# A change to a kernel

A Trainium2 kernel in raw Bass. Each change is traced through the code before it is run; then its result is given, and at the end why.

## The inputs

From the reference program:

~~~python
kernel_name = 'mk_prb_d1_jaxref_r8_5e9536'
~~~

The reference program's inputs, by name, type and shape:

~~~text
L0_attn_x: float32 [8, 512, 256]
L0_attn_W_cq: float32 [256, 128]
L0_attn_q_scale: float32 [128]
L0_attn_W_dq_nope: float32 [128, 2048]
L0_attn_W_dq_rope: float32 [128, 1024]
L0_attn_W_ckv: float32 [256, 64]
L0_attn_kv_scale: float32 [64]
L0_attn_W_dk_nope: float32 [64, 2048]
L0_attn_W_dv: float32 [64, 2048]
L0_attn_W_krope: float32 [256, 64]
L0_attn_W_o: float32 [2048, 256]
L0_ffn_gate_w: float32 [256, 32]
L0_ffn_wg: float32 [32, 256, 96]
L0_ffn_wu: float32 [32, 256, 96]
L0_ffn_wd: float32 [32, 96, 256]
L0_ffn_sg: float32 [256, 192]
L0_ffn_su: float32 [256, 192]
L0_ffn_sd: float32 [192, 256]
~~~

## The kernel

This version passes the check below. Parts that the changes do not touch are left out, as marked.

~~~python
from contextlib import ExitStack
import concourse.bass as bass
from concourse import mybir
F32 = mybir.dt.float32
F32R = mybir.dt.float32r
BF16 = mybir.dt.bfloat16
I32 = mybir.dt.int32
U8 = mybir.dt.uint8
ALU = mybir.AluOpType
ACT = mybir.ActivationFunctionType
AX = mybir.AxisListType
P = 128
B, S, H = 8, 512, 256
TT = S // P
KC = H // P
NH, NOPE, ROPE, VD = 16, 128, 64, 128
HALF = ROPE // 2
QR, KVR = 128, 64
NP_ = NH // 2
NE, FE, FSH, TOPK = 32, 96, 192, 6
HALFK = TOPK // 2
SC = -(-FSH // P)
NT = B * TT
HB = B // 2
GT = NT // 2
NTILE = NT * TOPK + NE
# ... lines 27 to 38 left out
Q_ORDER = [3, 2, 1, 0]
SWAP = [(i + 16) % 32 for i in range(32)]
def split(dve, act, hi, lo, src, hi_sem, hi_value, lo_sem, hi_inc=1):
    if act is not None:
        act.activation(hi, src, ACT.Copy).then_inc(hi_sem, hi_inc)
# ... lines 44 to 46 left out
def product3(pe, out, lhs, rhs, first, last, **kw):
    (lh, ll), (rh, rl) = lhs, rhs
    pe.matmul(out, lh, rh, start=first, stop=False, **kw)
    pe.matmul(out, lh, rl, start=False, stop=False, **kw)
    return pe.matmul(out, ll, rh, start=False, stop=last, **kw)
def build(nc, x, wc, wqr, nopeT, dkT, dvT, wo, qscale, kvscale, rope, route_row, tile_no, wgu, wd, sgu, sd, out):
    with ExitStack() as top:
        def sem(name):
            return top.enter_context(nc.semaphore(name))
# ... lines 56 to 68 left out
        def sb(name, shape, dt=F32):
            return top.enter_context(nc.sbuf_tensor(name, shape, dt))
# ... lines 71 to 74 left out
        ident = sb("ident", [P, P])
        owner = sb("owner", [2, P], U8)
        mask = sb("mask_add", [P, S])
        done = HeadsDone(sem)
        weights = ExpertWeights(nc, top, sem)
        owner_stored = sem("owner_stored")
        ps = top.enter_context(nc.psum_tensor("ps", [P, 8, 512], F32))
        with ExitStack() as ctx:
            attention(nc, ctx, sem, x, wc, wqr, nopeT, dkT, dvT, wo, qscale, kvscale, rope, route_row, tile_no, sgu, sd,
                      xn_dram, base_dram, nqt_dram, nkv_dram, kt_dram, wq_dram, wvo_dram, rope_dram, sorted_x, tile_expert,
                      comb, slot_of, slot_top, slot_no, ident, owner, owner_stored, mask, done, ps, weights, wgu, wd)
        with ExitStack() as ctx:
            last = LastHeads(nc, ctx, sem)
            experts(nc, sem, last, rope_dram, nqt_dram, kt_dram, nkv_dram, wq_dram, wvo_dram, done,
                    wgu, wd, sorted_x, sorted_y, ident, ps, weights)
            heads_last(nc, ctx, sem, last, mask, nqt_dram, nkv_dram, base_dram, sorted_y,
                       slot_no, ident, done, ps, out, weights)
def attention(nc, ctx, sem, x, wc, wqr, nopeT, dkT, dvT, wo, qscale, kvscale, rope, route_row, tile_no, sgu, sd,
              xn_dram, base_dram, nqt_dram, nkv_dram, kt_dram, wq_dram, wvo_dram, rope_dram, sorted_x, tile_expert,
# ... lines 94 to 99 stand in the diff
    rope_t = sb("rope_t", [P, 2, S])
    minus_half = sb("minus_half", [P, 2 * TT])
    nqt = [sb(f"f_nqt{i}", [P, 2, S], F32R) for i in range(2)]
    nkv = [sb(f"f_nkv{i}", [P, TT, KVR]) for i in range(2)]
    x_res = sb("f_x_res", [P, TT, H])
# ... lines 105 to 109 left out
    sd_sb = latents(nc.sbuf_tensor("sd_sb", [P, SC, H], F32))
    XBUF = 3
    x_in = [latents(nc.sbuf_tensor(f"x_in{i}", [P, TT, H], F32)) for i in range(XBUF)]
# ... lines 113 to 122 left out
    loaded = sem("weights_loaded")
# ... lines 124 to 131 left out
    with ExitStack() as pctx:
# ... lines 133 to 144 left out
        with nc.Block() as block:
            @block.sync
            def _(sp):
# ... lines 148 to 153 left out
                sp.dma_start(wc_sb[:], wc).then_inc(loaded, 16)
                sp.dma_start(rope_sb[:], rope).then_inc(table_loaded, 16)
                for chunk, at, first, n in ((0, 0, 0, P), (1, 0, FSH, P), (2, 0, P, FSH - P), (2, FSH - P, FSH + P, FSH - P)):
                    sp.dma_start(sgu_sb[:, :, chunk, at:at + n], sgu[:, :, first:first + n]).then_inc(loaded, 16)
                sp.dma_start(sd_sb[:, 0, :], sd[:, 0, :]).then_inc(loaded, 16)
                sp.dma_start(sd_sb[FSH - P:P, 1, :], sd[0:FSH - P, 1, :]).then_inc(loaded, 16)
                sp.dma_start(kvs_bc[:], kvscale.rearrange("(a r) -> a r", a=1).to_broadcast([P, KVR]))\
                  .then_inc(loaded, 16)
                sp.dma_start(route_c[:], route_row.to_broadcast([P, NSTEP + NE * NE])).then_inc(loaded, 16)
                sp.dma_start(tile_c[:], tile_no).then_inc(loaded, 16)
# ... lines 164 to 169 left out
                sp.wait_ge(loaded, 10 * 16)
                sp.wait_ge(table_loaded, 16)
            @block.gpsimd
            def _(pool):
                pool.memset(ident[:], 0.0).then_inc(consts_ready, 1)
                pool.memset(mask[:], 0.0).then_inc(consts_ready, 1)
# ... lines 176 to 213 left out
            def _(dve):
# ... lines 215 to 217 left out
                for h in range(2):
                    for a in range(2):
                        dve.tensor_scalar(by_quad[:, :, h, :, a, :], halves[:, :, h, a, :, :], qs[:, 0:1], SCALE,
                                          ALU.mult, ALU.mult).then_inc(prep_dve, 1)
                dve.wait_ge(absorbed, 1)
                dve.tensor_scalar(wq_f[:, :, 0, :].rearrange("p n (h r) -> p n h r", h=2),
                                  absorbed_ps.rearrange("p (n h) r -> p n h r", h=2), qs[:, 0:1], SCALE,
                                  ALU.mult, ALU.mult).then_inc(prep_dve, 1)
                dve.wait_ge(prep_dve, 5)
                split(dve, None, wq_s[0][:], wq_s[1][:], wq_f[:], prep_hi, 1, prep_lo)
                dve.wait_ge(absorbed, 2)
                split(dve, None, wvo_s[0][:], wvo_s[1][:], wvo_ps, prep_hi, 2, prep_lo)
# ... lines 230 to 233 left out
                    for h in range(2):
                        for a in range(2):
                            dve.tensor_copy(to[:, :, h, :, a, :], of[:, :, a, :, :]).then_inc(table_spread, 1)
    with lctx:
# ... lines 238 to 244 stand in the diff
            xn_dram, base_dram, nqt_dram, nkv_dram, kt_dram, tile_expert, zeros, zero_part, zeros_stored, EARLY,
            route_c, tile_c, earlier, every, slot_of, slot_top, slot_no, owner, owner_stored, f_nqt, f_nkv, x_res, done, weights):
    def sb(name, shape, dt=F32):
        return ctx.enter_context(nc.sbuf_tensor(name, shape, dt))
    room_a, room_b, room_c = weights.rooms()
# ... lines 250 to 254 left out
    xn = room_b.sb("xn", [P, TT, H])
    xnt = [room_a.sb(f"xnt{i}", [P, KC, S]) for i in range(2)]
    hidden = room_a.sb("sh_hidden", [P, SC, S])
    at = room_a.sb("sh_at", [P, SC, S])
# ... lines 259 to 269 left out
    nkv = room_c.sb("nkv_out", [P, TT, KVR])
    nqt = room_b.sb("nqt_out", [P, 2, S], F32R)
# ... lines 272 to 280 left out
    mask = sb("mask", [P, NT, NE], BF16)
# ... lines 282 to 324 left out
    with nc.Block() as block:
        @block.sync
        def _(sp):
# ... lines 328 to 335 left out
            def store_latents(i):
                sp.wait_ge(nq_lo, i + 1)
                sp.dma_start(nqt_dram[i], nqt[:].bitcast(F32)).then_inc(nq_stored, 16)
# ... lines 339 to 341 left out
            def body(i, j):
# ... lines 343 to 354 left out
                sp.dma_start(nkv_dram[i], nkv[:]).then_inc(nkv_stored, 16)
# ... lines 356 to 361 left out
            for i in range(2):
                sp.dma_start(f_nqt[i][:].bitcast(F32), nqt_dram[0]).then_inc(done.nqt_loaded[i], 16)
            for i in range(2):
                sp.dma_start(f_nkv[i][:], nkv_dram[0]).then_inc(done.nkv_loaded[i], 16)
            sp.dma_start(x_res[:], base_t[0]).then_inc(done.xres_loaded, 16)
# ... lines 367 to 524 left out
        def _(dve):
# ... lines 526 to 561 left out
            def latents(i):
# ... lines 563 to 574 left out
                for a in range(2):
                    part = slice(a * HALF, (a + 1) * HALF)
# ... lines 577 to 642 left out
            def routes():
                steps = [0]
                def chain(ins):
                    steps[0] += 1
                    ins.then_inc(route_chain, 1)
                    dve.wait_ge(route_chain, steps[0])
# ... lines 649 to 687 left out
    def sb(self, name, shape, dt=F32):
        size = 4
        for n in shape[1:]:
            size *= n
        assert self.at + size <= self.end, name
        tensor = self.nc.alloc_sbuf_tensor_at(name, shape, dt, offset=self.at)
        self.at += size
        return tensor
class ExpertWeights:
    CHUNKS = 8
    EACH = NE // CHUNKS
# ... lines 699 to 701 left out
    def __init__(self, nc, ctx, sem):
        size = KC * self.UP + self.DOWN
        ctx.enter_context(nc.sbuf_tensor("expert_region", [P, size // 4], F32))
        self.nc, self.size = nc, size
        self.start = nc.sbuf_base - size
        whole = Room(nc, self.start, size)
# ... lines 708 to 723 left out
    def load_chunk(self, sp, n, wgu, wd):
        part = slice(n * self.EACH, (n + 1) * self.EACH)
        for kc in range(KC):
            sp.dma_start(self.wgu[kc][:, part, :], wgu[:, kc, part, :]).then_inc(self.chunk_loaded[n], 16)
        sp.dma_start(self.wd[:, part, :], wd[:, part, :]).then_inc(self.chunk_loaded[n], 16)
# ... lines 729 to 735 left out
class HeadsDone:
    def __init__(self, sem):
        self.nqt_loaded = [sem(f"nqt_loaded{i}") for i in range(2)]
        self.nkv_loaded = [sem(f"nkv_loaded{i}") for i in range(2)]
        self.xres_loaded = sem("xres_loaded")
        self.q_ready, self.q_abs, self.q_rope, self.q_done = sem("q_ready"), sem("q_abs"), sem("q_rope"), sem("q_done")
        self.q_turned, self.norms_turned, self.norms_copied = sem("q_turned"), sem("norms_turned"), sem("norms_copied")
        self.s_ready, self.max_ready, self.exp_done = sem("s_ready"), sem("max_ready"), sem("exp_done")
        self.rinv_ready, self.spread_ready = sem("rinv_ready"), sem("spread_ready")
# ... lines 745 to 751 stand in the diff
        return ctx.enter_context(nc.sbuf_tensor(name, shape, dt))
    room_a, room_b, room_c = weights.rooms()
# ... lines 754 to 760 stand in the diff
    carrier = sb("f_carrier", [P, ROWS])
    qa = room_c.sb("f_qa", [P, S])
    qb = sb("f_qb", [P, S])
    qt = [[room_b.sb(f"f_qt{i}{j}", [P, S]) for j in range(2)] for i in range(2)]
# ... lines 765 to 767 left out
    spread = sb("f_spread", [P, 2, TT, 2, KVR])
    one = sb("f_one", [P, 1])
    prob = room_a.sb("f_prob", [P, 2, TT, S])
    pt = room_b.sb("f_pt", [P, 2, PT_W])
    norms = room_c.sb("f_norms", [P, S])
    lat = room_c.sb("f_lat", [P, 2, S])
    lat_s = [room_c.sb("f_lat_hi", [P, NP_, S], F32R), sb("f_lat_lo", [P, NP_, S], F32R)]
    q_ps = [ps[:, 0, :], ps[:, 1, :]]
# ... lines 776 to 780 left out
    nqt_loaded, nkv_loaded, xres_loaded = done.nqt_loaded, done.nkv_loaded, done.xres_loaded
    q_ready, q_abs, q_rope, q_done = done.q_ready, done.q_abs, done.q_rope, done.q_done
    q_turned, norms_turned, norms_copied = done.q_turned, done.norms_turned, done.norms_copied
# ... lines 784 to 827 left out
    with nc.Block() as block:
        @block.sync
        def _(sp):
# ... lines 831 to 833 left out
            def during(b):
                sp.wait_ge(q_ready, 2 * (NP_ * b + QUART))
                sp.dma_start(nqt[0][:].bitcast(F32), nqt_dram[b + 1]).then_inc(nqt_loaded[0], 16)
                sp.wait_ge(pv_ready, NP_ * b + QUART)
                sp.dma_start(nkv[0][:], nkv_dram[b + 1]).then_inc(nkv_loaded[0], 16)
                sp.wait_ge(q_ready, 2 * (NP_ * b + NP_))
                sp.dma_start(nqt[1][:].bitcast(F32), nqt_dram[b + 1]).then_inc(nqt_loaded[1], 16)
                sp.wait_ge(res_added, 4 * b + 2)
                sp.dma_start(x_res[:], base_t[b + 1]).then_inc(xres_loaded, 16)
                sp.wait_ge(pv_ready, NP_ * b + NP_)
                sp.dma_start(nkv[1][:], nkv_dram[b + 1]).then_inc(nkv_loaded[1], 16)
                sp.wait_ge(res_added, 4 * b + 4)
                sp.dma_start(base_dram[bass.ds(TT * b, TT)].rearrange("t p h -> p t h"), res[:]).then_inc(res_stored, 16)
# ... lines 847 to 850 left out
            for k in range(2):
                sp.dma_start(wq_dram[k], wq_s[k][:].bitcast(F32)).then_inc(kept, 16)
                sp.dma_start(wvo_dram[k], wvo_s[k][:].bitcast(F32)).then_inc(kept, 16)
            sp.dma_start(rope_dram, rope_t[:]).then_inc(kept, 16)
# ... lines 855 to 863 left out
            sp.dma_start(base_dram[TT * (HB - 1):TT * HB].rearrange("t p h -> p t h"), res[:]).then_inc(res_stored, 16)
# ... lines 865 to 904 left out
        def _(pe):
            def queries(b, p, after_piece=None):
                if not (b == 0 and p == 0):
                    pe.wait_ge(q_abs, NH * b + 2 * p)
                    pe.wait_ge(q_rope, NP_ * b + p)
                if NP_ * b + p > 2:
                    pe.wait_ge(norms_copied, NP_ * b + p - 2)
                if p % QUART == 0:
                    pe.wait_ge(nqt_loaded[p // QUART], 16 * b + 16)
                for part in range(2):
                    if part == 1 and after_piece is not None:
                        pe.wait_ge(res_added, after_piece)
                    product3(pe, q_ps[part], [w[:, p, part, :] for w in wq_s],
                             [nqt[p // QUART][:, i, :] for i in range(2)], True, True).then_inc(q_ready, 1)
# ... lines 919 to 998 left out
        def _(act):
            def queries_latent(b, p):
                act.wait_ge(q_ready, 2 * (NP_ * b + p) + 1)
                for i in range(2):
                    act.activation(qt[p % 2][i][0:KVR, :], q_ps[0][i * KVR:(i + 1) * KVR, :], ACT.Copy).then_inc(q_abs, 1)
            def exps(b, g, k):
                qt = Q_ORDER[k]
# ... lines 1006 to 1010 left out
            def turned(b, g):
                act.wait_ge(pt_ready, NH * b + g + 1)
                act.activation(pt[:, g % 2, 512:PT_W], pt_ps[:, 512:PT_W], ACT.Copy).then_inc(pt_act, 1)
            def copy_norms(b, p):
                act.wait_ge(norms_turned, NP_ * b + p + 1)
                act.wait_ge(lat_normed, NP_ * b + p)
                act.activation(norms[:], norms_ps, ACT.Copy).then_inc(norms_copied, 1)
            def latent_hi(b, q):
                act.wait_ge(lat_normed, NP_ * b + q + 1)
                act.activation(lat_s[0][:, q, :], lat[:, q % 2, :], ACT.Copy).then_inc(lat_hi, 1)
            def step(bt, g):
                p, par = divmod(g, 2)
                nxt = bt.next_pair(p)
                if g < NH and par == 0:
# ... lines 1025 to 1027 left out
                    act.dma_start(xn_row[t % ROWS][:, 0:H], xn_dram[t]).then_inc(row_loaded[t % ROWS], 16)
# ... lines 1029 to 1049 left out
        def _(dve):
            def queries_rope(b, p):
                dve.wait_ge(q_ready, 2 * (NP_ * b + p) + 2)
                dve.stream_shuffle(qb[:], q_ps[1], SWAP)
                dve.tensor_tensor(qa[:], q_ps[1], rope_t[:, 0, :], ALU.mult).then_inc(q_rope, 1)
                dve.wait_ge(q_rope, NP_ * b + p + 1)
                dve.tensor_tensor(qb[:], qb[:], rope_t[:, 1, :], ALU.mult).then_inc(q_done, 1)
            def queries_sum(b, p, i):
                dve.wait_ge(q_done, NP_ * b + p + 1)
                rows = slice(i * ROPE, (i + 1) * ROPE)
                dve.tensor_tensor(qt[p % 2][i][KVR:P, :], qa[rows, :], qb[rows, :], ALU.add).then_inc(q_turned, 1)
            def maxima(b, g, k):
                qt = Q_ORDER[k]
# ... lines 1063 to 1067 left out
                dve.tensor_tensor_reduce(prob[:, i, qt, 0:w], s_ps[k % 2][:, 0:w], mask[:, S - w:S], -1.0, -MASKED,
                                         ALU.add, ALU.min, negmax[:, i, qt:qt + 1]).then_inc(max_ready, 1)
# ... lines 1070 to 1075 left out
            def latent_norm(b, p):
# ... lines 1077 to 1080 left out
                dve.tensor_tensor(lat[:, p % 2, :], o_ps, norms[:], ALU.mult).then_inc(lat_normed, 1)
            def residual(b, rnd, tp):
# ... lines 1083 to 1090 left out
                dve.tensor_tensor(tiles, acc_ps, base, ALU.add).then_inc(res_added, 1)
# ... lines 1092 to 1127 left out
            queries_rope(0, 0)
            queries_sum(0, 0, 0)
# ... lines 1130 to 1132 left out
def heads_last(nc, ctx, sem, last, mask, nqt_dram, nkv_dram, base_dram, sorted_y,
               slot_no, ident, done, ps, out, weights):
    def sb(name, shape, dt=F32):
        return ctx.enter_context(nc.sbuf_tensor(name, shape, dt))
    room = weights.whole()
    QUART = NP_ // 2
    NSUM = 4
    GROUP = NH // 2
    res = room.sb("l_res", [P, TT, H])
# ... lines 1142 to 1150 stand in the diff
    spread = sb("l_spread", [P, 2, TT, 2, KVR])
    prob = room.sb("l_prob", [P, 2, TT, S])
    pt = room.sb("l_pt", [P, 2, PT_W])
    norms = room.sb("l_norms", [P, S])
    lat = room.sb("l_lat", [P, 2, S])
    lat_s = [room.sb("l_lat_hi", [P, NP_, S], F32R), room.sb("l_lat_lo", [P, NP_, S], F32R)]
    q_ps = [ps[:, 0, :], ps[:, 1, :]]
    s_ps = [ps[:, 2, :], ps[:, 3, :]]
    norms_ps = ps[:, 0, :]
    pt_ps = ps[:, 4:7, :].rearrange("p b n -> p (b n)")
    o_ps = ps[:, 7, :]
    acc_ps = ps[:, 1, :].rearrange("p (t n) -> p t n", t=2)
    nqt_loaded, nkv_loaded = done.nqt_loaded, done.nkv_loaded
    q_ready, q_abs, q_rope, q_done = done.q_ready, done.q_abs, done.q_rope, done.q_done
    q_turned, norms_turned, norms_copied = done.q_turned, done.norms_turned, done.norms_copied
# ... lines 1166 to 1171 left out
    base_loaded = [sem(f"sums_base{i}") for i in range(NSUM)]
    sums_stored = [sem(f"sums_stored{i}") for i in range(NSUM)]
# ... lines 1174 to 1177 left out
    class Batches:
# ... lines 1179 to 1188 left out
        def group(self, g):
            n, step = divmod(NH * (self.now - HB) + g, GROUP)
            return (n, step) if 0 <= n < len(GROUPS) else (None, step)
# ... lines 1192 to 1214 left out
    with nc.Block() as block:
        @block.sync
        def _(sp):
            def store_out(b):
                sp.wait_ge(res_added, 4 * b + 4)
                sp.dma_start(out_t[b], res[:]).then_inc(res_stored, 16)
            def during(b):
                sp.wait_ge(q_ready, 2 * (NP_ * b + QUART))
                sp.dma_start(nqt[0][:].bitcast(F32), nqt_dram[b + 1]).then_inc(nqt_loaded[0], 16)
                sp.wait_ge(pv_ready, NP_ * b + QUART)
                sp.dma_start(nkv[0][:], nkv_dram[b + 1]).then_inc(nkv_loaded[0], 16)
                sp.wait_ge(q_ready, 2 * (NP_ * b + NP_))
                sp.dma_start(nqt[1][:].bitcast(F32), nqt_dram[b + 1]).then_inc(nqt_loaded[1], 16)
                sp.wait_ge(pv_ready, NP_ * b + NP_)
                sp.dma_start(nkv[1][:], nkv_dram[b + 1]).then_inc(nkv_loaded[1], 16)
# ... lines 1230 to 1234 left out
            for buf in range(1, NSUM, 2):
                sp.wait_ge(sums_stored[buf], 16 * (len(GROUPS) // NSUM))
        @block.gpsimd
        def _(pool):
            def gather(n, m):
                k, t = divmod(m, TT)
                chain = gathered[n % 2][t]
                if k == 0 and t == 0:
                    pool.wait_ge(base_loaded[n % NSUM], 16 * (n // NSUM) + 16)
                if n >= 2 or k > 0:
                    pool.wait_ge(chain, 16 * (TOPK * (n // 2) + k))
                pool.indirect_dma_start(sums[n % NSUM][:, t, :], None, sorted_y,
                                        bass.IndirectOffsetOnAxis(ap=slot_no[:, TT * GROUPS[n] + t, k:k + 1], axis=0),
                                        compute_op=ALU.add).then_inc(chain, 16)
            def step(bt, g):
                n, at = bt.group(g)
# ... lines 1251 to 1256 stand in the diff
            def queries(b, p, after_piece=None):
                if not (b == 0 and p == 0):
                    pe.wait_ge(q_abs, NH * b + 2 * p)
                    pe.wait_ge(q_rope, NP_ * b + p)
                if NP_ * b + p > 2:
# ... lines 1262 to 1269 stand in the diff
                    product3(pe, q_ps[part], [w[:, p, part, :] for w in wq_s],
                             [nqt[p // QUART][:, i, :] for i in range(2)], True, True).then_inc(q_ready, 1)
            def scores(b, g, k):
                n = Q_ORDER[k]
                if k == 0:
                    pe.wait_ge(q_turned, NH * b + g + 1)
                    pe.wait_ge(q_abs, NH * b + g + 1)
# ... lines 1277 to 1279 left out
                mm = pe.matmul(s_ps[k % 2][:, 0:w], qt[g // 2 % 2][g % 2][:, n * P:w], kt[b - HB][:, 0:w], start=True, stop=True)
                mm.then_inc(s_ready, 1)
            def turn_norms(b, p):
                pe.wait_ge(q_abs, min(NH * b + 2 * p + 6, NH * B))
# ... lines 1284 to 1323 left out
            def step(bt, g):
                p, par = divmod(g, 2)
                todo = bt.piece(g)
                if todo:
                    def read():
                        pe.wait_ge(q_rope, NP_ * bt.now + p + 1)
# ... lines 1330 to 1332 left out
                if par == 0 and bt.next_pair(p):
                    queries(*bt.next_pair(p), 4 * todo[0] + 2 * todo[1] + todo[2] + 1 if todo else None)
# ... lines 1335 to 1338 left out
                    turn_norms(b, h // 2)
                    values(b, h // 2)
                if g < NH:
                    scores(bt.now, g, 2)
                if bt.back(g, 1):
# ... lines 1344 to 1350 stand in the diff
        @block.scalar
        def _(act):
            def load_base(n):
                if n >= NSUM and n % 2 == 1:
                    act.wait_ge(sums_stored[n % NSUM], 16 * (n // NSUM))
                if n >= NSUM and n % 2 == 0:
                    act.wait_ge(res_added, 4 * GROUPS[n - NSUM] + 2)
                act.dma_start(sums[n % NSUM][:], base_t[GROUPS[n]]).then_inc(base_loaded[n % NSUM], 16)
            def store_sums(n):
                for t in range(TT):
                    act.wait_ge(gathered[1][t], 16 * TOPK * (n // 2 + 1))
                act.dma_start(out_t[GROUPS[n]], sums[n % NSUM][:]).then_inc(sums_stored[n % NSUM], 16)
            def queries_latent(b, p):
                act.wait_ge(q_ready, 2 * (NP_ * b + p) + 1)
                for i in range(2):
                    act.activation(qt[p % 2][i][0:KVR, :], q_ps[0][i * KVR:(i + 1) * KVR, :], ACT.Copy).then_inc(q_abs, 1)
            def exps(b, g, k):
                qt = Q_ORDER[k]
# ... lines 1369 to 1371 left out
                act.activation(prob[:, i, qt, 0:w], prob[:, i, qt, 0:w], ACT.Exp, bias=negmax[:, i, qt:qt + 1],
                               scale=-1.0, accum_out=rowsum[:, g // 2 % 2, i, qt:qt + 1]).then_inc(exp_done, 1)
            def turned(b, g):
                act.wait_ge(pt_ready, turns(b) + g + 1)
                first = 512 * (g % 2)
                act.activation(pt[:, g % 2, first:PT_W], pt_ps[:, first:PT_W], ACT.Copy).then_inc(pt_act, 1)
            def spread_inverses(b, p):
                act.wait_ge(rinv_ready, NP_ * b + p + 1)
                act.activation(spread[:, p % 2], rinv[:, p % 2].rearrange("p i t -> p t i").unsqueeze(3)
                               .to_broadcast([P, TT, 2, KVR]), ACT.Copy).then_inc(spread_ready, 1)
            def copy_norms(b, p):
                act.wait_ge(norms_turned, NP_ * b + p + 1)
                act.wait_ge(lat_normed, NP_ * b + p)
                act.activation(norms[:], norms_ps, ACT.Copy).then_inc(norms_copied, 1)
            def latent_hi(b, q):
                act.wait_ge(lat_normed, NP_ * b + q + 1)
                act.activation(lat_s[0][:, q, :], lat[:, q % 2, :], ACT.Copy).then_inc(lat_hi, 1)
            def step(bt, g):
                p, par = divmod(g, 2)
                nxt = bt.next_pair(p)
                n, at = bt.group(g)
                if at == 2 and n is not None and n + 1 < len(GROUPS):
                    load_base(n + 1)
                n, at = bt.group(g - GROUP)
                if at == 3 and n is not None and n % 2 == 1:
                    store_sums(n)
                if g < NH:
                    exps(bt.now, g, 0)
                if nxt and par == 0:
                    queries_latent(*nxt)
                if g < NH:
                    exps(bt.now, g, 1)
                if par == 0 and bt.back(g, 2):
                    b, h = bt.back(g, 2)
                    spread_inverses(b, h // 2)
                if par == 1 and bt.back(g, 3):
                    b, h = bt.back(g, 3)
                    copy_norms(b, h // 2)
                if par == 1 and bt.back(g, 5):
                    b, h = bt.back(g, 5)
                    latent_hi(b, h // 2)
                if g < NH:
                    exps(bt.now, g, 2)
                if bt.back(g, 1):
                    turned(*bt.back(g, 1))
# ... lines 1417 to 1423 stand in the diff
            def queries_rope(b, p):
                dve.wait_ge(q_ready, 2 * (NP_ * b + p) + 2)
                dve.stream_shuffle(qb[:], q_ps[1], SWAP)
                dve.tensor_tensor(qa[:], q_ps[1], rope_t[:, 0, :], ALU.mult).then_inc(q_rope, 1)
                dve.wait_ge(q_rope, NP_ * b + p + 1)
                dve.tensor_tensor(qb[:], qb[:], rope_t[:, 1, :], ALU.mult).then_inc(q_done, 1)
            def queries_sum(b, p, i):
                dve.wait_ge(q_done, NP_ * b + p + 1)
                rows = slice(i * ROPE, (i + 1) * ROPE)
                dve.tensor_tensor(qt[p % 2][i][KVR:P, :], qa[rows, :], qb[rows, :], ALU.add).then_inc(q_turned, 1)
            def maxima(b, g, k):
                qt = Q_ORDER[k]
                i = g % 2
                w = (qt + 1) * P
# ... lines 1438 to 1440 left out
                dve.tensor_tensor_reduce(prob[:, i, qt, 0:w], s_ps[k % 2][:, 0:w], mask[:, S - w:S], -1.0, -MASKED,
                                         ALU.add, ALU.min, negmax[:, i, qt:qt + 1]).then_inc(max_ready, 1)
# ... lines 1443 to 1448 left out
            def latent_norm(b, p):
# ... lines 1450 to 1453 left out
                dve.tensor_tensor(lat[:, p % 2, :], o_ps, norms[:], ALU.mult).then_inc(lat_normed, 1)
# ... lines 1455 to 1458 left out
            def residual(b, rnd, tp):
# ... lines 1460 to 1469 left out
                dve.tensor_tensor(tiles, acc_ps, base, ALU.add).then_inc(res_added, 1)
# ... lines 1471 to 1480 left out
            def step(bt, g):
# ... lines 1482 to 1493 left out
                if nxt and par == 1:
                    queries_rope(*nxt)
                if now:
                    maxima(bt.now, g, 2)
                if nxt and par == 1:
                    queries_sum(*nxt, 0)
                if par == 1 and bt.back(g, 5):
                    b, h = bt.back(g, 5)
                    latent_lo(b, h // 2)
                if now:
# ... lines 1504 to 1512 stand in the diff
class LastHeads:
    def __init__(self, nc, ctx, sem):
        def sb(name, shape, dt=F32):
            return ctx.enter_context(nc.sbuf_tensor(name, shape, dt))
        self.wq = [sb("l_wq_hi_h", [P, NP_, 2, P], F32R), sb("l_wq_lo_h", [P, NP_, 2, P], F32R)]
        self.wvo = [sb("l_wvo_hi_h", [P, NP_, H], F32R), sb("l_wvo_lo_h", [P, NP_, H], F32R)]
        self.rope = sb("l_rope_t", [P, 2, S])
# ... lines 1520 to 1525 stand in the diff
        if n < 2:
            sp.dma_start(self.wq[n][:].bitcast(F32), wq_dram[n]).then_inc(self.loaded, 16)
        elif n < 4:
            sp.dma_start(self.wvo[n - 2][:].bitcast(F32), wvo_dram[n - 2]).then_inc(self.loaded, 16)
        elif n == 4:
            sp.dma_start(self.rope[:], rope_dram).then_inc(self.loaded, 16)
        elif n < 5 + B - HB:
            b = n - 5
            sp.dma_start(self.kt[b][:], kt_dram[b]).then_inc(self.loaded, 16)
        elif n < 7 + B - HB:
            i = n - 5 - (B - HB)
            sp.dma_start(self.nqt[i][:].bitcast(F32), nqt_dram[HB]).then_inc(done.nqt_loaded[i], 16)
            sp.dma_start(self.nkv[i][:], nkv_dram[HB]).then_inc(done.nkv_loaded[i], 16)
def experts(nc, sem, last, rope_dram, nqt_dram, kt_dram, nkv_dram, wq_dram, wvo_dram, done,
            wgu, wd, sorted_x, sorted_y, ident, ps, weights):
    with ExitStack() as ctx:
        sorted_tiles(nc, ctx, sem, last, rope_dram, nqt_dram, kt_dram, nkv_dram, wq_dram, wvo_dram, done,
                     wgu, wd, sorted_x, sorted_y, ident, ps, weights)
def sorted_tiles(nc, ctx, sem, last, rope_dram, nqt_dram, kt_dram, nkv_dram, wq_dram, wvo_dram, done,
                 wgu, wd, sorted_x, sorted_y, ident, ps, weights):
    def sb(name, shape, dt=F32):
        return ctx.enter_context(nc.sbuf_tensor(name, shape, dt))
    ITER = 32
    PAIRS = ITER // 2
    NIT = NTILE // ITER
    AHEAD, EACH = weights.AHEAD, weights.EACH
    rows_in, wgu_sb, wd_sb, expert_row = weights.rows_in, weights.wgu, weights.wd, weights.expert_row
    in_loaded, chunk_loaded, expert_loaded = weights.in_loaded, weights.chunk_loaded, weights.expert_loaded
    OUT = 4
    rows_out = [sb(f"rows_out{i}", [P, 2, H]) for i in range(OUT)]
    xt = [sb(f"xt_e{i}", [P, KC, P]) for i in range(2)]
    hidden = [sb(f"hidden{i}", [P, FE]) for i in range(2)]
    act_f = [sb(f"act_f{i}", [P, FE]) for i in range(2)]
    at = [sb(f"at{i}", [FE, P]) for i in range(2)]
# ... lines 1560 to 1569 stand in the diff
    y_ready, y_copied = sem("y_ready"), sem("y_copied")
    in_pairs = sorted_x.rearrange("(r s p) h -> r p s h", s=2, p=P)
    out_pairs = sorted_y.rearrange("(r s p) h -> r p s h", s=2, p=P)
    def iterations(eng, body):
        for i in range(NIT):
            body(i)
    def tile(i, j, lag):
        c = ITER * i + j - lag
        return None if isinstance(c, int) and not 0 <= c < NTILE else c
    with nc.Block() as block:
        @block.sync
        def _(sp):
# ... lines 1582 to 1585 left out
            def store(r):
                sp.wait_ge(y_copied, 2 * r + 2)
                sp.dma_start(out_pairs[r], rows_out[r % OUT][:]).then_inc(out_stored[r % OUT], 16)
            def body(i):
                for d in range(PAIRS):
                    if i == 0 and d % 2 == 0 and weights.EARLY + d // 2 < weights.CHUNKS:
                        weights.load_chunk(sp, weights.EARLY + d // 2, wgu, wd)
                    if i == 1 and d == 0:
                        sp.wait_ge(done.res_stored, 16 * HB + 16)
                    if i == 1:
                        last.load(sp, d, rope_dram, nqt_dram, kt_dram, nkv_dram, wq_dram, wvo_dram, done)
                    r = PAIRS * i + d
                    if r >= 2:
                        store(r - 2)
                    if AHEAD <= r + AHEAD - 1 < NTILE // 2:
                        load(r + AHEAD - 1, (d + AHEAD - 1) % AHEAD)
# ... lines 1602 to 1609 stand in the diff
            def steps(i, js):
                read = {}
                def read_experts(j):
                    first = ITER // 4 * i + j // 4
                    read[j // 4] = pe.value_load(words[0:1, bass.ds(first, 1)], min_val=0, max_val=ALL_LAST)
                def expert_of(j):
                    if j // 4 not in read:
                        read_experts(j)
                    return (read[j // 4] >> 8 * (j % 4)) & (NE - 1)
                for j in js:
                    par = j % 2
                    c = tile(i, j, 0)
                    if c is not None:
                        if par == 0:
                            pe.wait_ge(in_loaded[j // 2 % AHEAD], 16 * (PAIRS // AHEAD * i + j // (2 * AHEAD)) + 16)
                        for kc in range(KC):
                            mm = pe.transpose(xt_ps[par][:, kc * P:(kc + 1) * P],
                                              rows_in[j // 2 % AHEAD][:, par, kc * P:(kc + 1) * P], ident[:])
                        mm.then_inc(xt_ready, 1)
                    c = tile(i, j, 1)
                    if c is not None:
                        owner = expert_of(j - 1)
                        pe.wait_ge(xt_copied, c + 1)
                        if c % EACH == 0 and c // EACH < weights.CHUNKS:
                            pe.wait_ge(chunk_loaded[c // EACH], 16 * (KC + 1))
                        for kc in range(KC):
                            mm = pe.matmul(gu_ps[1 - par], xt[1 - par][:, kc, :],
                                           wgu_sb[kc][:, bass.ds(owner, 1), :].rearrange("p a f -> p (a f)"),
                                           start=kc == 0, stop=kc == KC - 1)
                        mm.then_inc(gu_ready, 1)
                    if j % 4 == 0 and tile(i, j, 0) is not None:
                        read_experts(j)
                    c = tile(i, j, 2)
                    if c is not None:
                        pe.wait_ge(act_done, c + 1)
                        pe.transpose(at_ps[par], act_f[par][:], ident[:]).then_inc(at_ready, 1)
                    c = tile(i, j, 3)
                    if c is not None:
                        owner = expert_of(j - 3)
                        pe.wait_ge(at_copied, c + 1)
                        if not (isinstance(c, int) and c < 2):
                            pe.wait_ge(y_copied, c - 1)
# ... lines 1652 to 1659 stand in the diff
                for j in js:
                    par = j % 2
                    c = tile(i, j, 0)
                    if c is not None:
                        act.wait_ge(xt_ready, c + 1)
                        act.activation(xt[par][:].rearrange("p k t -> p (k t)"), xt_ps[par], ACT.Copy)\
                           .then_inc(xt_copied, 1)
                    c = tile(i, j, 1)
                    if c is not None:
                        act.wait_ge(gu_ready, c + 1)
                        act.activation(hidden[1 - par][:], gu_ps[1 - par][:, 0:FE], ACT.Silu).then_inc(silu_done, 1)
                    c = tile(i, j, 3)
                    if c is not None:
                        r = c // 2
                        act.wait_ge(y_ready, c + 1)
                        if c % 2 == 0 and r >= OUT:
                            act.wait_ge(out_stored[r % OUT], 16 * (r // OUT))
                        act.activation(rows_out[r % OUT][:, c % 2, :], y_ps[1 - par], ACT.Copy)\
# ... lines 1678 to 1683 stand in the diff
            def steps(i, js):
                read = {}
                def read_experts(j):
                    first = ITER // 4 * i + j // 4
                    read[j // 4] = dve.value_load(words[0:1, bass.ds(first, 1)], min_val=0, max_val=ALL_LAST)
                def expert_of(j):
                    if j // 4 not in read:
                        read_experts(j)
                    return (read[j // 4] >> 8 * (j % 4)) & (NE - 1)
                for j in js:
                    par = j % 2
                    c = tile(i, j, 1)
                    if c is not None:
                        share = rows_in[(j - 1) // 2 % AHEAD][:, 1 - par, bass.ds(H + expert_of(j - 1), 1)]
                        dve.wait_ge(silu_done, c + 1)
                        dve.scalar_tensor_tensor(act_f[1 - par][:], hidden[1 - par][:], share,
                                                 gu_ps[1 - par][:, FE:2 * FE], ALU.mult, ALU.mult).then_inc(act_done, 1)
                    c = tile(i, j, 2)
                    if c is not None:
                        dve.wait_ge(at_ready, c + 1)
# ... lines 1704 to 1709 stand in the diff
    from concourse.bass_utils import run_bass_kernel_spmd
    def arr(name):
        return np.asarray(inputs["L0_" + name])
    def rows(a, n=P):
        return a.reshape(-1, n, a.shape[-1]).transpose(1, 0, 2)
    halves = np.concatenate([np.arange(0, ROPE, 2), np.arange(1, ROPE, 2)])
    wqr = arr("attn_W_dq_rope").reshape(QR, NH, ROPE)[:, :, halves]
# ... lines 1717 to 1720 left out
    inv_freq = (np.float32(1.0) / np.float32(10000.0) ** (np.arange(HALF, dtype=np.float32) * np.float32(2.0 / ROPE)))
    ang = np.arange(S, dtype=np.float32)[:, None] * inv_freq.astype(np.float32)[None, :]
# ... lines 1723 to 1753 left out
~~~

## The check

Each version is built for the chip and then run in the instruction-level simulator with its race detector on. The run must end, and the outputs must be finite and agree with the reference within bounds. A version can fail by a data race, a semaphore race, a deadlock, NaN or inf, wrong values, a read of memory that it has not written, or a refusal by the build. The simulator fills memory that was never written with NaN and refuses most reads of bytes that still belong to an earlier tile. The race detector takes semaphore waits and drains, with what follows from them, as order. Queue order serves between TensorE's matmuls and transposes, except in the row-tile case below; on another engine it does not order a compute instruction's write after an earlier compute instruction's read, whatever the distance. It also counts as data races, when nothing orders them, two engines on one PSUM bank and 32-partition quadrant, reads included; two matmuls from different row tiles of one tiling mode into one bank and quadrant; and two Pool instructions in which different Q7 cores both read or both write the same 16 partitions, the cores being counted from each operand's start partition. A wait on an engine's compute instruction covers its earlier compute instructions. Most reads of SBUF or PSUM bytes last written under another tensor's name are refused, padding included.

## Change 1, to the kernel above

~~~diff
--- before.py
+++ after.py
@@ -94,6 +94,7 @@
               comb, slot_of, slot_top, slot_no, ident, owner, owner_stored, mask, done, ps, weights, wgu, wd):
     def sb(name, shape, dt=F32):
         return ctx.enter_context(nc.sbuf_tensor(name, shape, dt))
+    res = sb("f_res", [P, TT, H])
     wq_s = [sb("wq_hi", [P, NP_, 2, P], F32R), sb("wq_lo", [P, NP_, 2, P], F32R)]
     wvo_s = [sb("wvo_hi", [P, NP_, H], F32R), sb("wvo_lo", [P, NP_, H], F32R)]
     kt_s = sb("kt_s", [P, HB, S])
@@ -238,7 +239,7 @@
         project(nc, lctx, sem, x_t, x_in, x_loaded, XBUF, wc_sb, sgu_sb, sd_sb, kvs_bc, kt_s, rope_sb, minus_half, ident, comb, ps,
                 xn_dram, base_dram, nqt_dram, nkv_dram, kt_dram, tile_expert, zeros, zero_part, zeros_stored, EARLY,
                 route_c, tile_c, earlier, every, slot_of, slot_top, slot_no, owner, owner_stored, nqt, nkv, x_res, done, weights)
-    heads_first(nc, ctx, sem, nqt, nkv, x_res, wq_s, wvo_s, kt_s, rope_t, ident, mask, ps,
+    heads_first(nc, ctx, sem, nqt, nkv, x_res, res, wq_s, wvo_s, kt_s, rope_t, ident, mask, ps,
                 nqt_dram, nkv_dram, wq_dram, wvo_dram, rope_dram, base_dram, xn_dram, sorted_x, comb, slot_no, zeros, zero_part, zeros_stored, EARLY, done,
                 weights, wgu, wd, tile_expert, owner_stored)
 def project(nc, ctx, sem, x_t, x_in, x_loaded, XBUF, wc_sb, sgu_sb, sd_sb, kvs_bc, kt_s, rope_sb, minus_half, ident, comb, ps,
@@ -745,7 +746,7 @@
         self.pt_dve, self.pv_ready, self.lat_normed = sem("pt_dve"), sem("pv_ready"), sem("lat_normed")
         self.lat_hi, self.lat_lo = sem("lat_hi"), sem("lat_lo")
         self.acc_ready, self.res_added, self.res_stored = sem("acc_ready"), sem("res_added"), sem("res_stored")
-def heads_first(nc, ctx, sem, nqt, nkv, x_res, wq_s, wvo_s, kt_s, rope_t, ident, mask, ps,
+def heads_first(nc, ctx, sem, nqt, nkv, x_res, res, wq_s, wvo_s, kt_s, rope_t, ident, mask, ps,
                 nqt_dram, nkv_dram, wq_dram, wvo_dram, rope_dram, base_dram, xn_dram, sorted_x, comb, slot_no, zeros, zero_part, zeros_stored, EARLY, done,
                 weights, wgu, wd, tile_expert, owner_stored):
     def sb(name, shape, dt=F32):
@@ -754,7 +755,6 @@
     QUART = NP_ // 2
     TILES = NT // HB
     ROWS = 4
-    res = sb("f_res", [P, TT, H])
     primer = sb("f_primer", [P, 1])
     carry = sb("f_carry", [P, 2 * TT])
     xn_row = [sb(f"f_xn_row{i}", [P, HW]) for i in range(ROWS)]
@@ -1142,9 +1142,8 @@
     carry = sb("l_carry", [P, 2 * TT])
     wq_s, wvo_s, rope_t, kt, nqt, nkv = last.wq, last.wvo, last.rope, last.kt, last.nqt, last.nkv
     sums = [sb(f"l_sums{i}", [P, TT, H]) for i in range(NSUM)]
-    qa = room.sb("l_qa", [P, S])
-    qb = sb("l_qb", [P, S])
-    qt = [[room.sb(f"l_qt{i}{j}", [P, S]) for j in range(2)] for i in range(2)]
+    qa, qb = last.qa, last.qb
+    qt = [last.qt, [room.sb(f"l_qt1{j}", [P, S]) for j in range(2)]]
     negmax = sb("l_negmax", [P, 2, TT])
     rowsum = sb("l_rowsum", [P, 2, 2, TT])
     rinv = sb("l_rinv", [P, 2, 2, TT])
@@ -1251,6 +1250,8 @@
                 if n is not None:
                     for m in range(HALFK * at, HALFK * (at + 1)):
                         gather(n, m)
+            for o, stored in enumerate(weights.out_stored):
+                pool.wait_ge(stored, 16 * (NTILE // 2 // len(weights.out_stored)))
             pipeline(step)(pool)
         @block.tensor
         def _(pe):
@@ -1262,8 +1263,6 @@
                     pe.wait_ge(norms_copied, NP_ * b + p - 2)
                 if p % QUART == 0:
                     pe.wait_ge(nqt_loaded[p // QUART], 16 * b + 16)
-                if b == HB and p == 0:
-                    pe.wait_ge(last.loaded, 16 * last.LOADS)
                 for part in range(2):
                     if part == 1 and after_piece is not None:
                         pe.wait_ge(res_added, after_piece)
@@ -1344,7 +1343,6 @@
                     turn(*bt.back(g, 1))
                 if g < NH:
                     scores(bt.now, g, 3)
-            queries(HB, 0)
             pipeline(step)(pe)
             for tp in range(2):
                 piece(B - 1, 1, tp, lambda: pe.wait_ge(res_added, 4 * (B - 1) + 2 + tp))
@@ -1417,7 +1415,6 @@
                 if g < NH:
                     exps(bt.now, g, 3)
             load_base(0)
-            queries_latent(HB, 0)
             pipeline(step)(act)
         @block.vector
         def _(dve):
@@ -1504,9 +1501,6 @@
                     maxima(bt.now, g, 3)
                 if par == 0 and bt.back(g, 1):
                     turned(*bt.back(g, 1))
-            dve.wait_ge(last.loaded, 16 * last.LOADS)
-            queries_rope(HB, 0)
-            queries_sum(HB, 0, 0)
             pipeline(step)(dve)
             for tp in range(2):
                 residual(B - 1, 1, tp)
@@ -1520,6 +1514,9 @@
         self.kt = [sb(f"l_kt{i}", [P, S]) for i in range(B - HB)]
         self.nqt = [sb(f"l_nqt{i}", [P, 2, S], F32R) for i in range(2)]
         self.nkv = [sb(f"l_nkv{i}", [P, TT, KVR]) for i in range(2)]
+        self.qa = sb("l_qa", [P, S])
+        self.qb = sb("l_qb", [P, S])
+        self.qt = [sb(f"l_qt0{j}", [P, S]) for j in range(2)]
         self.loaded = sem("l_weights_loaded")
         self.LOADS = 2 + 2 + 1 + (B - HB)
     def load(self, sp, n, rope_dram, nqt_dram, kt_dram, nkv_dram, wq_dram, wvo_dram, done):
@@ -1560,10 +1557,11 @@
     ALL_LAST = sum((NE - 1) << 8 * k for k in range(4))
     words = expert_row[:].bitcast(I32)
     xt_ps = [ps[:, i, 0:H] for i in range(2)]
+    q_ps = [ps[:, 0, :], ps[:, 1, :]]
     gu_ps = [ps[:, 2 + i, 0:2 * FE] for i in range(2)]
     at_ps = [ps[0:FE, 4 + i, 0:P] for i in range(2)]
     y_ps = [ps[:, 6 + i, 0:H] for i in range(2)]
-    out_stored = [sem(f"rows_stored{i}") for i in range(OUT)]
+    out_stored = weights.out_stored = [sem(f"rows_stored{i}") for i in range(OUT)]
     xt_ready, xt_copied = sem("ext_ready"), sem("ext_copied")
     gu_ready, silu_done, act_done = sem("gu_ready"), sem("silu_done"), sem("act_done")
     at_ready, at_copied = sem("at_ready"), sem("at_copied")
@@ -1602,8 +1600,6 @@
             iterations(sp, body)
             for r in range(NTILE // 2 - 2, NTILE // 2):
                 store(r)
-            for o in range(OUT):
-                sp.wait_ge(out_stored[o], 16 * (NTILE // 2 // OUT))
         @block.tensor
         def _(pe):
             pe.wait_ge(expert_loaded, 16)
@@ -1652,8 +1648,16 @@
                         pe.matmul(y_ps[1 - par], at[1 - par][:],
                                   wd_sb[:, bass.ds(owner, 1), :].rearrange("p a h -> p (a h)"), start=True, stop=True)\
                           .then_inc(y_ready, 1)
+            def first_queries():
+                pe.wait_ge(last.loaded, 16 * last.LOADS)
+                pe.wait_ge(done.nqt_loaded[0], 16 * HB + 16)
+                for part in range(2):
+                    product3(pe, q_ps[part], [w[:, 0, part, :] for w in last.wq],
+                             [last.nqt[0][:, i, :] for i in range(2)], True, True).then_inc(done.q_ready, 1)
             iterations(pe, lambda i: steps(i, range(ITER)))
-            steps(NIT, range(3))
+            steps(NIT, range(1))
+            first_queries()
+            steps(NIT, range(1, 3))
         @block.scalar
         def _(act):
             def steps(i, js):
@@ -1678,6 +1682,9 @@
                            .then_inc(y_copied, 1)
             iterations(act, lambda i: steps(i, range(ITER)))
             steps(NIT, range(3))
+            act.wait_ge(done.q_ready, 2 * NP_ * HB + 1)
+            for i in range(2):
+                act.activation(last.qt[i][0:KVR, :], q_ps[0][i * KVR:(i + 1) * KVR, :], ACT.Copy).then_inc(done.q_abs, 1)
         @block.vector
         def _(dve):
             dve.wait_ge(expert_loaded, 16)
@@ -1704,6 +1711,15 @@
                         dve.tensor_copy(at[par][:], at_ps[par]).then_inc(at_copied, 1)
             iterations(dve, lambda i: steps(i, range(ITER)))
             steps(NIT, range(3))
+            dve.wait_ge(last.loaded, 16 * last.LOADS)
+            dve.wait_ge(done.q_ready, 2 * NP_ * HB + 2)
+            dve.stream_shuffle(last.qb[:], q_ps[1], SWAP)
+            dve.tensor_tensor(last.qa[:], q_ps[1], last.rope[:, 0, :], ALU.mult).then_inc(done.q_rope, 1)
+            dve.wait_ge(done.q_rope, NP_ * HB + 1)
+            dve.tensor_tensor(last.qb[:], last.qb[:], last.rope[:, 1, :], ALU.mult).then_inc(done.q_done, 1)
+            dve.wait_ge(done.q_done, NP_ * HB + 1)
+            dve.tensor_tensor(last.qt[0][KVR:P, :], last.qa[0:ROPE, :], last.qb[0:ROPE, :], ALU.add)\
+               .then_inc(done.q_turned, 1)
 def kernel(**inputs):
     import numpy as np
     import concourse.bacc as bacc
~~~

### Trace

1. Hunks in order.
- `f_res` ([P,TT,H], 4 KiB) moves from `heads_first` to the front of `attention`, and is passed down.
- `l_qa`, `l_qb` and the two `l_qt0j` tensors move into `LastHeads`, so they exist during the experts. `l_qt1j` stays in the room.
- Pool in `heads_last` gains waits on `weights.out_stored`.
- The PE wait on `last.loaded` goes, as do the calls `queries(HB, 0)`, `queries_latent(HB, 0)`, `queries_rope` and `queries_sum(HB, 0, 0)`, plus the DVE wait on `last.loaded`.
- `sorted_tiles` gains `q_ps` on banks 0 and 1, publishes `out_stored`, and loses SP's final waits on it.
- PE gains `first_queries()` between tail steps 0 and 1. ACT and DVE gain the matching tails.

2. `f_res` first. It becomes the first tensor in `attention`'s context, so it shares its start with the first tensor of the next context, `l_wq_hi_h` (8*2*128*4 = 8192 bytes). Could the last store from `f_res`, still in flight after `heads_first`, meet a write there? `last.load` writes `wq` only at `i == 1`, after `sp.wait_ge(done.res_stored, 16 * HB + 16)`. The wait stands before the loads on the same queue, so the new position is covered.

3. New PE writes to banks 0 and 1. `xt_ps` uses them too, and ACT reads them as `xt_ps[par]`. NT = 32, NTILE = 32*6+32 = 224, NIT = 7. In `steps(NIT, range(1))`, lag 0 gives c = 224, hence None; lag 1 gives c = 223 and `pe.wait_ge(xt_copied, 224)`. All transposes have then been copied out, so `first_queries` has the banks to itself. Tail steps 1 and 2 touch only the `at` and `y` banks, 4 to 7.

4. Do the readers of those banks collide with the second product? ACT waits `q_ready` for 2*8*4+1 = 65 and reads bank 0 while PE writes bank 1. DVE waits for 66 before reading bank 1. Earlier pairs contribute 2*32 = 64, so 65 and 66 are the two new increments. ACT and DVE sit on different banks.

5. Operands of `first_queries`. `last.loaded` counts 2+2+1+4 = 9 loads, and PE waits for all 144. `nqt_loaded[0]` must reach 16*4+16 = 80: four loads for the first heads plus one from `last.load`. SP issues these at i = 1, d = 0..10, with stores needing only early tiles, so PE cannot block SP from reaching them. Tail work on ACT and DVE precedes their query waits, and PE needs no query result before its steps 1 and 2. No cycle forms.

6. The DVE tail. The shuffle writes `qb`, the next instruction writes `qa` and increments `q_rope`; the wait for 33 covers the shuffle as well. The product updates `qb`, and the wait on `q_done` for 33 precedes the sum. Its SBUF inputs `qa[0:64]` and `qb[0:64]` both start in quadrant 0, and it writes partitions 64 to 127 of `qt[0]`. ACT writes partitions 0 to 63 of both. The other half, `queries_sum(HB, 0, 1)`, lies in DVE step lines left out; the removed prologue also summed only i = 0. The aliases `qa, qb = last.qa, last.qb` keep one tensor and one name in both functions.

7. Waits that went with removed code. `heads_last` PE reads `kt`, `wq` and `wvo` without a `last.loaded` wait, but PE itself waited for all 144 in `first_queries`. DVE waited before using `last.rope`. `nqt_loaded[1]` is still awaited in `queries` at p = 4.

8. The moved store waits need two questions, because a store has a DRAM side and an SBUF side. On the DRAM side, 224//2 = 112 pair stores over 4 slots make 28 each, so 448. Pool waits for 448 on all four before `pipeline(step)(pool)`, hence before every gather from `sorted_y`. The semaphores come from the `top` stack, so they stay valid. That side is ordered.

9. The SBUF side: who now holds `rows_out` until the last stores have read it? `rows_out` comes from `sorted_tiles`' context, freed on return from `experts`. It is the first allocation there, right above `LastHeads`: four slots of 2*256*4 = 2048 bytes, 8 KiB in all. `heads_last` then allocates from the same mark with `ctx`: `carry = sb("l_carry", [P, 2 * TT])`, 32 bytes, then `sums` of 4*256*4 = 4096 bytes each. `l_sums0` therefore covers about bytes 32 to 4128 of that region: nearly all of `rows_out0`, all of `rows_out1` and the start of `rows_out2`. `l_sums1` covers the rest.

10. Does any remaining wait cover the last stores? Pairs 108, 109, 110 and 111 use slots 0 to 3. ACT's `act.wait_ge(out_stored[r % OUT], 16 * (r // OUT))` at r = 108 asks for 16*27, which is satisfied by store 104; at r = 111 it is satisfied by 107. Thus 108 to 111 are never awaited inside the experts. SP issues 110 and 111 as its last act, with the deleted loop formerly following. The Trainium skill's DMA page says that the completion semaphore is the ordering available, and that neither issue order nor a common queue orders DMAs. Engines meeting at the block's end does not show that those DMAs have landed.

11. First writer in `heads_last`: ACT runs `load_base(0)` before its pipeline. For n = 0 both guards are false, so `act.dma_start(sums[0][:], base_t[GROUPS[0]])` issues with no wait. It writes `l_sums0` over `rows_out0` and `rows_out1`, which stores 108 and 109 read. Pool's new waits do not hold ACT, and they come on another engine in the new block. `load_base(1)` at step 2 likewise writes over slots 2 and 3. The write after the DMA read is unordered in every schedule.

12. Space: the experts carry 8 KiB more, and the later phase 6 KiB more outside the room. The full total cannot be formed from the printed lines, and the growth is small.

13. Weighing: the bank reuse, counts and query handoff hold. The removed SP loop guarded both `sorted_y` and the recycled bytes of `rows_out`, while its replacement guards only the former. A race between store 108 or 109 and the load of `l_sums0` is the expected first report. The remaining uncertainty is whether the block's exit, which is not printed, completes SP's DMAs.

Verdict before the run: it fails with a data race (chance of passing: 14 in 100).

### Result

The version failed with a data race.

~~~text
RaceCondition: Single-core race (core 0)
WRITE(l_sums0) without proper synchronization with prior op READ(rows_out0) that updates rows_stored0 to 448, but this WRITE only waited on rows_stored0 >= 432. Both are SDMA packets (numbered per (queue, engine) ring, over the whole run, in the order their producers registered them): prior is packets on HWDGE queue of SP (qSPDynamicHW) engines 0,1,2,3,4,5,6,7,8,9,10,11,12,13,14,15 (#363 on engine 0); current is packets on HWDGE queue of Activation (qActDynamicHW) engines 0,1,2,3,4,5,6,7,8,9,10,11,12,13,14,15 (#32 on engine 0): different DMA queues, and nothing but a waited semaphore orders pa [cut]
Prior Instruction I-8593 :  SP DMACopy wait:S[y_copied]>=218 out=[dt.float32@sorted_y_set+7077888:[[256, 128], [32768, 2], [1, 256]]] in=[dt.float32@rows_out0_set:[[512, 128], [256, 2], [1, 256]]] queue=qSPDynamicHW mode=Copy oob_is_err=True cce_op=AluOpType.bypass single_packet=False ant_dge_precooked=True  update:S[rows_stored0]+=16
Current Instruction I-24353 : ACT DMACopy out=[dt.float32@l_sums0_set:[[1024, 128], [256, 4], [1, 256]]] in=[dt.float32@base_dram_set+524288:[[256, 128], [32768, 4], [1, 256]]] queue=qActDynamicHW mode=Copy oob_is_err=True cce_op=AluOpType.bypass single_packet=False ant_dge_precooked=True  update:S[sums_base0]+=16
~~~

## Trying a fix

Steps 9 to 11 found it: the cut message pairs store 108 from `rows_out0`, raising `rows_stored0` to 448, with `load_base(0)` writing `l_sums0`, covered only to 432. ACT needs all four final counts. `l_carry` also overlies `rows_out0`, so DVE, its likely writer, needs slot 0.

~~~diff
--- before.py
+++ after.py
@@ -1415,8 +1415,11 @@
                 if g < NH:
                     exps(bt.now, g, 3)
+            for stored in weights.out_stored:
+                act.wait_ge(stored, 16 * (NTILE // 2 // len(weights.out_stored)))
             load_base(0)
             pipeline(step)(act)
         @block.vector
         def _(dve):
+            dve.wait_ge(weights.out_stored[0], 16 * (NTILE // 2 // len(weights.out_stored)))
             def queries_rope(b, p):
                 dve.wait_ge(q_ready, 2 * (NP_ * b + p) + 2)
~~~

Every base load now follows all four counts of 448, so stores 108 to 111 have read their slots before `l_sums0` or `l_sums1` is written. The DVE wait covers the 32 bytes of `l_carry`. The stores are already issued, so no cycle forms, and no memory is added. PE and SP stay free of the wait. The main risk is a fault in the new query handoff or in left-out lines that this race hid. Chance of passing: 83 in 100.

The patched version passed the check.

The run confirms order between the last stores and ACT's base loads; it was not run on a chip. The patch cures the fault and keeps the early queries, but ACT and DVE begin `heads_last` only after their waits, giving up overlap with the last stores. PE and SP gain no wait of their own, but follow both engines' results. The DVE wait guesses at the left-out writer of `l_carry`; no run tested it alone.

## Why change 1 failed

In the passing kernel the reuse of the `rows_out` bytes was protected by SP's waits for the full count on every slot before its block ended. The Pool waits that replaced them order the gathers from `sorted_y`, not the next writer of the source bytes.

The deciding rule is in the message and on the Trainium skill's DMA page: different queues are ordered only by an awaited completion semaphore. A chip could therefore store the loaded base rows into `sorted_y`; not run.

The trace in hindsight. The forecast of the trace was right. Steps 9, 10 and 11 decided it, and they hold. The doubt left in step 13, whether the block's exit completes SP's DMAs, is settled for the checker: it does not. The further overlap in step 11, `load_base(1)` over slots 2 and 3, was not reported; the patched version orders it behind the same four ACT waits. The 32 bytes of `l_carry` over slot 0, which step 9 places, were not reported either. The four early loads counted in step 5 rest partly on left-out calls to `during`, and the other half sum in step 6 on left-out DVE lines.

To carry over. When a final wait on DMA stores is moved to another engine, list both sides of those stores: the readers of the destination and every next tensor placed on the source bytes. Check that each next writer of the source bytes waits for the full completion count itself or follows from such a wait.
